# Unshared 3x3 convolution, 16-neighbour graph attention, normalisation and residual

A Trainium2 kernel in raw Bass, and a series of changes to it. Each change is traced through the code, then its result is given.

The kernel runs its stages one after another through DRAM buffers: it normalises the input, convolves it with weights that differ at each position, prepares features and tables, attends over the sixteen best neighbours of each point, and normalises the output. Each stage is a block in which every engine has its own instruction stream, and semaphores with start credits such as `MUL_FREE` order the reuse of buffers. In `convolve` the tensor engine turns the weights into `w_ps`, the scalar engine copies them to `w_turned`, matmuls accumulate three `k` steps in `conv_ps`, and the vector engine copies the result to `conv_sb`. In `attend` each tile of 128 points passes through a software pipeline with lags: scores, search and `merge`, the check of doubtful ties, logits in a ring of five `masked` slots, `Exp`, transposition, weighted sum and output. The lags fix the step in which an engine handles a tile, and the semaphores fix the order between engines.

## The inputs

The reference program's inputs, by name, type and shape:

~~~text
x: float32 [32, 32, 56, 56]
L0_conv_weight: float32 [32, 3136, 288]
L0_conv_bias: float32 [32, 3136]
L1_conv_W_emb: float32 [32, 32]
L1_conv_b_emb: float32 [32]
L1_conv_W_att: float32 [64, 1]
L1_conv_b_att: float32 [1]
L1_conv_W_conv: float32 [64, 32]
L1_conv_b_conv: float32 [32]
L1_conv_gamma: float32 [32]
L1_conv_beta: float32 [32]
~~~

## The kernel

This version passes the check below. Parts that the changes do not touch are left out, as marked.

~~~python
from contextlib import ExitStack
import concourse.bass as bass
from concourse import mybir
FP32 = mybir.dt.float32
U32 = mybir.dt.uint32
BF16 = mybir.dt.bfloat16
ALU = mybir.AluOpType
ACT = mybir.ActivationFunctionType
AX = mybir.AxisListType
BATCH, C, H, W = 32, 32, 56, 56
N = H * W
K = 3
IN_DIM = C * K * K
NEIGHBOURS = 16
P = 128
PER = P // C
GROUPS = BATCH // PER
HP, WP = H + 2, W + 2
EPS = 1e-5
SLOPE = 0.1
UNIT_SCALE = 2.0 ** 36
CH = 448
NCH = N // CH
QN = N // PER
QH = H // PER
ROWLEN = C + 1
TCOLS = 112
TSTEP = N // TCOLS
# ... lines 29 to 31 left out
def normalise_input(nc, x, xg):
    x_rows = x.rearrange("b c h w -> (b c) (h w)")
    with ExitStack() as stack:
        enter = stack.enter_context
        x_in = enter(nc.sbuf_tensor("x_in", [P, 2, N], FP32))
        padded = enter(nc.sbuf_tensor("padded", [P, 2, H, WP], FP32))
        stats = enter(nc.sbuf_tensor("stats", [P, 2, NCH, 6], FP32))
        moments = enter(nc.sbuf_tensor("moments", [P, 2, 2], FP32))
        std = enter(nc.sbuf_tensor("std", [P, 2], FP32))
        scale = enter(nc.sbuf_tensor("scale", [P, 2], FP32))
        shift = enter(nc.sbuf_tensor("shift", [P, 2], FP32))
        eps = enter(nc.sbuf_tensor("eps", [P, 1], FP32))
        zero_row = enter(nc.sbuf_tensor("zero_row", [C, BATCH * WP], FP32))
        x_loaded0 = enter(nc.semaphore("n0_x_loaded0"))
        x_loaded1 = enter(nc.semaphore("n0_x_loaded1"))
        cleared = enter(nc.semaphore("n0_cleared"))
        chain = enter(nc.semaphore("n0_chain"))
        moments_ready = enter(nc.semaphore("n0_moments_ready"))
        std_ready = enter(nc.semaphore("n0_std_ready"))
        coef_ready = enter(nc.semaphore("n0_coef_ready"))
        normed = enter(nc.semaphore("n0_normed"))
        border_stored = enter(nc.semaphore("n0_border"))
        stored0 = enter(nc.semaphore("n0_stored0"))
        stored1 = enter(nc.semaphore("n0_stored1"))
# ... lines 56 to 60 left out
        def _(pool):
            with pool.Fori(0, GROUPS // 2) as i:
                for par in range(2):
                    g = i * 2 + par
                    pool.wait_ge(normed, g + 1)
                    pool.dma_start(x_in[:, par, :], x_rows[bass.ds(g * P, P), :]).then_inc(x_loaded[par], 16)
        @block.vector
        def _(dve):
            nc.vector.memset(padded[:], 0.0).then_inc(cleared, 1)
            nc.vector.memset(eps[:], EPS).then_inc(cleared, 1)
            nc.vector.memset(zero_row[:], 0.0).then_inc(cleared, 1)
            with dve.Fori(0, GROUPS // 2) as i:
                for par in range(2):
                    g = i * 2 + par
                    dve.wait_ge(x_loaded[par], 16 * i + 16)
                    for c in range(NCH):
                        nc.vector.bn_stats(stats[:, par, c, :], x_in[:, par, c * CH:(c + 1) * CH]).then_inc(chain, 1)
                    dve.wait_ge(chain, NCH)
                    nc.vector.bn_aggr(moments[:, par, :], stats[:, par, :, :].rearrange("p a b -> p (a b)")).then_inc(moments_ready, 1)
                    dve.wait_ge(std_ready, g + 1)
                    nc.vector.reciprocal(scale[:, par:par + 1], std[:, par:par + 1]).then_inc(chain, 1)
                    dve.wait_ge(chain, NCH + 1)
                    nc.vector.scalar_tensor_tensor(shift[:, par:par + 1], moments[:, par, 0:1], -1.0, scale[:, par:par + 1],
                                                   ALU.mult, ALU.mult).then_inc(coef_ready, 1)
                    dve.sem_clear(chain)
        @block.scalar
        def _(act):
            act.sem_inc(normed, x_free_credit)
            act.wait_ge(cleared, 3)
            with act.Fori(0, GROUPS // 2) as i:
                for par in range(2):
                    g = i * 2 + par
                    act.wait_ge(moments_ready, g + 1)
                    nc.scalar.activation(std[:, par:par + 1], moments[:, par, 1:2], ACT.Sqrt, bias=eps[:, 0:1]).then_inc(std_ready, 1)
                    act.wait_ge(coef_ready, g + 1)
                    act.wait_ge(stored[par], 16 * PER * (i + 1))
                    nc.scalar.activation(padded[:, par, :, 1:1 + W], x_in[:, par, :].rearrange("p (h w) -> p h w", w=W),
                                         ACT.Identity, bias=shift[:, par:par + 1], scale=scale[:, par:par + 1]).then_inc(normed, 1)
        @block.sync
        def _(sp):
            for par in range(2):
                sp.sem_inc(stored[par], 16 * PER)
            sp.wait_ge(cleared, 3)
            sp.dma_start(xg[:, 0, :, :].rearrange("c b w -> c (b w)"), zero_row[:, :]).then_inc(border_stored, 16)
            sp.dma_start(xg[:, HP - 1, :, :].rearrange("c b w -> c (b w)"), zero_row[:, :]).then_inc(border_stored, 16)
            with sp.Fori(0, GROUPS // 2) as i:
                for par in range(2):
                    g = i * 2 + par
                    sp.wait_ge(normed, g + 1 + x_free_credit)
                    for j in range(PER):
                        sp.dma_start(xg[:, 1:1 + H, bass.ds(g * PER + j, 1), :].rearrange("c h b w -> c h (b w)"),
                                       padded[C * j:C * (j + 1), par, :, :]).then_inc(stored[par], 16)
            sp.wait_ge(border_stored, 32)
            for par in range(2):
                sp.wait_ge(stored[par], 16 * PER * (GROUPS // 2 + 1))
def convolve(nc, weight, xg, conv):
    SLOTS = 4
    AHEAD = 2
    CHUNKS = W // (2 * SLOTS)
    KC = K * C
    with ExitStack() as stack:
        enter = stack.enter_context
        windows = enter(nc.sbuf_tensor("windows", [KC, 2, PER, BATCH * WP], FP32))
        w_in = enter(nc.sbuf_tensor("w_in", [P, 2, SLOTS, IN_DIM], FP32))
        w_turned = enter(nc.sbuf_tensor("w_turned", [KC, 4, K * P], FP32))
        conv_sb = enter(nc.sbuf_tensor("conv_sb", [P, BATCH, QN], FP32))
        ident = enter(nc.sbuf_tensor("ident_c", [P, P], FP32))
        w_ps = enter(nc.psum_tensor("w_ps", [P, SLOTS, 512], FP32))
        conv_ps = enter(nc.psum_tensor("conv_ps", [P, 2, SLOTS, P], FP32))
        ident_ready = enter(nc.semaphore("c_ident"))
        win0 = enter(nc.semaphore("c_win0"))
        win1 = enter(nc.semaphore("c_win1"))
        w0 = enter(nc.semaphore("c_w0"))
        w1 = enter(nc.semaphore("c_w1"))
        turned = enter(nc.semaphore("c_turned"))
        wt_ready = enter(nc.semaphore("c_wt_ready"))
        multiplied = enter(nc.semaphore("c_multiplied"))
        copied = enter(nc.semaphore("c_copied"))
        out_stored = enter(nc.semaphore("c_out"))
        passed = enter(nc.semaphore("c_passed"))
# ... lines 141 to 144 left out
        TURN_FREE, WT_FREE, MUL_FREE, COPY_FREE = 2 * SLOTS, SLOTS, 2 * W * PER, 2
        def each_half(engine, body):
            with engine.Fori(0, QH // 2) as t:
                for r in range(2):
                    row = t * 2 + r
                    body(row, None, None, r, None)
                    with engine.Fori(0, CHUNKS) as j:
                        for u in range(2):
                            body(row, (row * CHUNKS + j) * (2 * SLOTS) + u * SLOTS, j, r, u)
        def each_half_written_out(engine, body):
            with engine.Fori(0, QH // 2) as t:
                for r in range(2):
                    row = t * 2 + r
                    body(row, None, None, r, None)
                    for j in range(CHUNKS):
                        for u in range(2):
                            body(row, row * W + (j * (2 * SLOTS) + u * SLOTS), j, r, u)
        @block.sync
        def _(sp):
            def body(row, before, j, r, u):
                if u is None:
                    sp.wait_ge(multiplied, row * (W * PER) + W * PER)
                    for k in range(K):
                        sp.dma_start(windows[k:KC:K, r, :, :],
                                     xg_rows[:, bass.ds(row + k, PER, QH), :]).then_inc(win_loaded[r], 16)
                    return
                sp.wait_ge(turned, before + SLOTS)
                for q in range(PER):
                    at = (row * W + j * (2 * SLOTS) + (u * SLOTS + q * QN)) * IN_DIM
                    sp.dma_start(w_in[C * q:C * (q + 1), u, :, :].rearrange("o s i -> o (s i)"),
                                 weight_rows[:, bass.ds(at, SLOTS * IN_DIM)]).then_inc(w_loaded[u], 16)
            each_half(sp, body)
            for q in range(PER):
                sp.wait_ge(copied, QN // SLOTS + COPY_FREE)
                sp.dma_start(conv[:, :, q * QN:(q + 1) * QN].rearrange("b c n -> c b n"),
                             conv_sb[C * q:C * (q + 1), :, :]).then_inc(out_stored, 16)
            sp.wait_ge(out_stored, 16 * PER)
        @block.gpsimd
        def _(pool):
            nc.gpsimd.memset(ident[:], 0.0).then_inc(ident_ready, 1)
            pool.wait_ge(ident_ready, 1)
            nc.gpsimd.affine_select(out=ident[:], in_=ident[:], compare_op=ALU.not_equal, fill=1.0, base=0,
                                    pattern=[[-1, P]], channel_multiplier=1).then_inc(ident_ready, 1)
        @block.tensor
        def _(pe):
            pe.sem_inc(turned, TURN_FREE)
            pe.sem_inc(multiplied, MUL_FREE)
            pe.wait_ge(ident_ready, 2)
            def turn(before, s, u):
                pe.wait_ge(wt_ready, before + (s + 1))
                for k in range(K):
                    last = nc.tensor.transpose(w_ps[0:KC, s, k * P:(k + 1) * P], w_in[:, u, s, k::K], ident[:])
                last.then_inc(turned, 1)
            def body(row, before, j, r, u):
                if u is None:
                    gate(pe, win_loaded[r], (row - r) * (8 * K) + 16 * K, passed)
                    return
                pe.wait_ge(w_loaded[u], (row * CHUNKS + j) * (16 * PER) + 16 * PER)
                for s in range(AHEAD):
                    turn(before, s, u)
                pe.wait_ge(copied, (row * CHUNKS + j) * 2 + (u + 1))
                for s in range(SLOTS):
                    if s + AHEAD < SLOTS:
                        turn(before, s + AHEAD, u)
                    pe.wait_ge(wt_ready, before + (s + 1 + WT_FREE))
                    for k in range(K):
                        for q in range(PER):
                            x_k = windows[:, r, q, :].rearrange("p (b w) -> p b w", w=WP)[:, :, j * (2 * SLOTS) + (u * SLOTS + s + k)]
                            last = nc.tensor.matmul(conv_ps[C * q:C * (q + 1), u, s, 0:BATCH],
                                                    w_turned[:, s, k * P + C * q:k * P + C * (q + 1)], x_k,
                                                    start=k == 0, stop=k == K - 1)
                            if k == K - 1:
                                last.then_inc(multiplied, 1)
            each_half_written_out(pe, body)
        @block.scalar
        def _(act):
            act.sem_inc(wt_ready, WT_FREE)
            def body(row, before, j, r, u):
                if u is None:
                    return
                for s in range(SLOTS):
                    act.wait_ge(turned, before + (s + 1 + TURN_FREE))
                    act.wait_ge(multiplied, before * PER + ((s - SLOTS + 1) * PER + MUL_FREE))
                    nc.scalar.activation(w_turned[:, s, :], w_ps[0:KC, s, 0:K * P], ACT.Copy).then_inc(wt_ready, 1)
            each_half(act, body)
        @block.vector
        def _(dve):
            dve.sem_inc(copied, COPY_FREE)
            def body(row, before, j, r, u):
                if u is None:
                    return
                dve.wait_ge(multiplied, before * PER + (SLOTS * PER + MUL_FREE))
                nc.vector.tensor_copy(conv_sb[:, :, bass.ds(row * W + (j * (2 * SLOTS) + u * SLOTS), SLOTS)],
                                      conv_ps[:, u, :, 0:BATCH].rearrange("p s b -> p b s")).then_inc(copied, 1)
            each_half(dve, body)
def prepare(nc, x, conv, bias, W_emb, W_att, feat, unit, base, half_sq, share, table):
    conv_rows, base_rows = conv.rearrange("b c n -> (b c) n"), base.rearrange("b c n -> (b c) n")
    x_rows = x.rearrange("b c h w -> (b c) (h w)")
    TBANK = 3
    TBANKS = -(-TSTEP // TBANK)
    TRING = 4
    TW = PER * ROWLEN
    STORES = 3 + 3 * PER
    with ExitStack() as stack:
        enter = stack.enter_context
        x1_sb = enter(nc.sbuf_tensor("x1_sb", [P, 2, N], FP32))
        x_sb = enter(nc.sbuf_tensor("x_sb", [P, 2, N], FP32))
        feat_sb = enter(nc.sbuf_tensor("feat_sb", [P, 2, N], FP32))
        unit_sb = enter(nc.sbuf_tensor("unit_sb", [P, 2, N], FP32))
        squares = enter(nc.sbuf_tensor("squares", [P, N], FP32))
        bias_sb = enter(nc.sbuf_tensor("bias_sb", [P, N], FP32))
        table_sb = enter(nc.sbuf_tensor("table_sb", [TCOLS, 2, PER, TSTEP, ROWLEN], FP32))
        half_sb = enter(nc.sbuf_tensor("half_sb", [2 * PER, N], FP32))
        stats = enter(nc.sbuf_tensor("stats_p", [P, NCH, 6], FP32))
        small = enter(nc.sbuf_tensor("small", [P, 2, 8], FP32))
        eps = enter(nc.sbuf_tensor("eps_p", [P, 1], FP32))
        halves = enter(nc.sbuf_tensor("halves", [P, 2 * PER], FP32))
        shares = enter(nc.sbuf_tensor("shares", [P, 2 * PER], FP32))
        to_table = enter(nc.sbuf_tensor("to_table", [P, PER, ROWLEN], FP32))
        w_emb_t = enter(nc.sbuf_tensor("w_emb_t", [C, PER, C], FP32))
        w_att = enter(nc.sbuf_tensor("w_att", [C, 2], FP32))
        half_ps = enter(nc.psum_tensor("half_ps", [P, 4, 512], FP32))
        table_ps = enter(nc.psum_tensor("table_ps", [P, TRING, 512], FP32))
        const_loaded = enter(nc.semaphore("p_const"))
        cleared = enter(nc.semaphore("p_cleared"))
        shares_made = enter(nc.semaphore("p_shares"))
        const_ready = enter(nc.semaphore("p_ready"))
        chain = enter(nc.semaphore("p_chain"))
        chain_act = enter(nc.semaphore("p_chain_act"))
        loaded0 = enter(nc.semaphore("p_loaded0"))
        loaded1 = enter(nc.semaphore("p_loaded1"))
        stored0 = enter(nc.semaphore("p_stored0"))
        stored1 = enter(nc.semaphore("p_stored1"))
        moments_ready = enter(nc.semaphore("p_moments"))
        std_ready = enter(nc.semaphore("p_std"))
        coef_ready = enter(nc.semaphore("p_coef"))
        feat_ready = enter(nc.semaphore("p_feat"))
        norm_ready = enter(nc.semaphore("p_norm"))
        rnorm_ready = enter(nc.semaphore("p_rnorm"))
        unit_ready = enter(nc.semaphore("p_unit"))
        squares_ready = enter(nc.semaphore("p_squares"))
        base_ready = enter(nc.semaphore("p_base"))
        half_made = enter(nc.semaphore("p_half_made"))
        half_ready = enter(nc.semaphore("p_half"))
        table_made = enter(nc.semaphore("p_table_made"))
        table_ready = enter(nc.semaphore("p_table"))
# ... lines 291 to 439 left out
        def _(pool):
            pool.sem_inc(half_ready, 1)
            pool.sem_inc(table_ready, 1)
            pool.wait_ge(cleared, 1)
            nc.gpsimd.affine_select(out=to_table[:, :, 0:C], in_=to_table[:, :, 0:C], compare_op=ALU.not_equal, fill=1.0,
                                    base=0, pattern=[[-C, PER], [-1, C]], channel_multiplier=1).then_inc(cleared, 1)
            with pool.Fori(0, GROUPS // 2) as i:
                for par in range(2):
                    g = i * 2 + par
                    pool.wait_ge(stored[par], (i + 1) * (16 * STORES))
                    pool.dma_start(x1_sb[:, par, :], conv_rows[bass.ds(g * P, P), :]).then_inc(loaded[par], 16)
                    pool.dma_start(x_sb[:, par, :], x_rows[bass.ds(g * P, P), :]).then_inc(loaded[par], 16)
def split_halves(nc, half_sq, pieces):
    COLS = BATCH * N // P
    with ExitStack() as stack:
        enter = stack.enter_context
        whole = enter(nc.sbuf_tensor("whole", [P, COLS], FP32))
        left = enter(nc.sbuf_tensor("left", [P, 2, COLS], FP32))
        piece = enter(nc.sbuf_tensor("piece", [P, 3, COLS], BF16))
        loaded = enter(nc.semaphore("s_loaded"))
        chain = enter(nc.semaphore("s_chain"))
        cut = enter(nc.semaphore("s_cut"))
        stored = enter(nc.semaphore("s_stored"))
        block = enter(nc.Block())
        @block.sync
        def _(sp):
            sp.dma_start(whole[:, :], half_sq.rearrange("(p n) -> p n", p=P)).then_inc(loaded, 16)
            for k in range(3):
                sp.wait_ge(cut, k + 1)
                sp.dma_start(pieces[k, :].rearrange("(p n) -> p n", p=P), piece[:, k, :]).then_inc(stored, 16)
            sp.wait_ge(stored, 48)
        @block.vector
        def _(dve):
            dve.wait_ge(loaded, 16)
            here = whole[:, :]
            for k in range(3):
                nc.vector.tensor_copy(piece[:, k, :], here).then_inc(cut, 1)
                if k < 2:
                    dve.wait_ge(cut, k + 1)
                    nc.vector.tensor_tensor(left[:, k, :], here, piece[:, k, :], ALU.subtract).then_inc(chain, 1)
                    dve.wait_ge(chain, k + 1)
                    here = left[:, k, :]
TILES = -(-N // P)
PAIR = 2 * TILES
ALL = BATCH * TILES
LAST = N % P
RING = 5
Y_TILES = 4
Y_GROUPS = -(-TILES // Y_TILES)
SUM_LAG = 4
NORM_LAG = 5
Y_LAG = 6
COPY_LAG = 7
STORE_LAG = 8
# ... lines 494 to 500 left out
    def count(self, rate=1, extra=0):
        return self.i * (PAIR * rate) + (self.at * rate + extra)
# ... lines 503 to 508 left out
    def groups(self, extra=0):
        return self.i * (2 * Y_GROUPS) + (self.at // TILES * Y_GROUPS + self.group + extra)
    def same_group_par(self, rate, extra=0):
        return self.i * (Y_GROUPS * rate) + ((self.at // TILES * Y_GROUPS + self.group) // 2 * rate + extra)
# ... lines 513 to 515 left out
    def group_at(self):
        first = self.group * Y_TILES * P
        return first, min(Y_TILES * P, N - first)
    def begins_group(self):
        return self.c % Y_TILES == 0
    def ends_group(self):
        return self.c % Y_TILES == Y_TILES - 1 or self.c == TILES - 1
# ... lines 523 to 532 left out
def attend(nc, feat, unit, pieces, share, table, W_emb, b_emb, W_att, b_att, W_conv, b_conv, y):
    BANK = 512
    SCH = 392
    QUAD = PER * SCH
    KD = C + 1
    PIECES = 3
    KP = C * (PER - 1) + PIECES
    H8 = NEIGHBOURS // 2
    PART = 224
    PARTS = N // PART
    EARLY = PARTS // 2
    POOL_COLS = N // 2
    GROUP = 4
    T_GROUPS = -(-TILES // GROUP)
    T_BANK, SUM_BANK, Y_BANK = 4 * BANK, 6 * BANK, 7 * BANK
    FLAG = Y_BANK + BANK - 1
    Y0 = 32
    NEVER = -3.0e38
    MARGIN = 1.0e12
    TINY = 2.0 ** -22
    OWN = TILES
    STEEP = 1.0 - SLOPE
    LOADS = 2 * PER + 4
    SCORED, SUMMED = 2 * PER, PER
    with ExitStack() as stack:
        enter = stack.enter_context
        points = enter(nc.sbuf_tensor("points", [P, 2, N], FP32))
        halves = enter(nc.sbuf_tensor("halves_a", [KP, 2, N], BF16))
        minus = enter(nc.sbuf_tensor("minus", [KP, P], BF16))
        shares = enter(nc.sbuf_tensor("shares_a", [P, 2, N], FP32))
        rows = enter(nc.sbuf_tensor("rows", [P, 2, TILES + 1, ROWLEN], FP32))
        own = enter(nc.sbuf_tensor("own", [P, 2, TILES + 1], FP32))
        masked = enter(nc.sbuf_tensor("masked", [P, RING, N], FP32))
        scores = enter(nc.sbuf_tensor("scores", [P, 2, N], FP32))
        turned_sb = enter(nc.sbuf_tensor("turned_sb", [P, 2, TILES, P], FP32))
        top = enter(nc.sbuf_tensor("top", [P, 1], FP32))
        minus_top = enter(nc.sbuf_tensor("minus_top", [P, RING], FP32))
        total = enter(nc.sbuf_tensor("total", [P, RING], FP32))
        found = enter(nc.sbuf_tensor("found", [P, 2, PARTS, H8], FP32))
        rest = enter(nc.sbuf_tensor("rest", [P, PARTS * H8], FP32))
        weight8 = enter(nc.sbuf_tensor("weight8", [P, PARTS, H8], FP32))
        best = enter(nc.sbuf_tensor("best", [P, NEIGHBOURS], FP32))
        bound = enter(nc.sbuf_tensor("bound", [P, 2], FP32))
        bound_low = enter(nc.sbuf_tensor("bound_low", [P, 2], FP32))
        over = enter(nc.sbuf_tensor("over", [P, 2], FP32))
        under = enter(nc.sbuf_tensor("under", [P, 2], FP32))
        margin = enter(nc.sbuf_tensor("margin", [P, 2], FP32))
        above = enter(nc.sbuf_tensor("above", [P, 1], FP32))
        doubts = enter(nc.sbuf_tensor("doubts", [1, 1], U32))
        ones = enter(nc.sbuf_tensor("ones", [P, 1], FP32))
        inverse = enter(nc.sbuf_tensor("inverse", [P, RING], FP32))
        inverse_sb = enter(nc.sbuf_tensor("inverse_sb", [P, P], FP32))
        agg = enter(nc.sbuf_tensor("agg", [P, 2, Y_TILES * P], FP32))
        own_feat = enter(nc.sbuf_tensor("own_feat", [KD, 2, Y_TILES * P], FP32))
        y_sb = enter(nc.sbuf_tensor("y_sb", [Y0 + C, 2, Y_TILES * P], FP32))
        ident = enter(nc.sbuf_tensor("ident_a", [P, P], FP32))
        emb_bias = enter(nc.sbuf_tensor("emb_bias", [C + 1, 1], FP32))
        spread = enter(nc.sbuf_tensor("spread", [C + 1, P], FP32))
        att_own = enter(nc.sbuf_tensor("att_own", [C + 1, 1], FP32))
        att_other = enter(nc.sbuf_tensor("att_other", [C + 1, 1], FP32))
        att_bias = enter(nc.sbuf_tensor("att_bias", [P, 1], FP32))
        y_own = enter(nc.sbuf_tensor("y_own", [KD, C], FP32))
        y_agg = enter(nc.sbuf_tensor("y_agg", [P, C], FP32))
        ps = enter(nc.psum_tensor("psum", [P, 8 * BANK], FP32))
        cleared = enter(nc.semaphore("a_cleared"))
        const_loaded = enter(nc.semaphore("a_const"))
        spread_ready = enter(nc.semaphore("a_spread"))
        bias_made = enter(nc.semaphore("a_bias"))
        bias_ready = enter(nc.semaphore("a_bias_ready"))
        ident_ready = enter(nc.semaphore("a_ident"))
        batch0 = enter(nc.semaphore("a_batch0"))
        batch1 = enter(nc.semaphore("a_batch1"))
        scored = enter(nc.semaphore("a_scored"))
        scores_in = enter(nc.semaphore("a_scores_in"))
        own_ready = enter(nc.semaphore("a_own"))
        rises_ready = enter(nc.semaphore("a_rises"))
        logits_ready = enter(nc.semaphore("a_logits"))
        doubt_ready = enter(nc.semaphore("a_doubt"))
        doubts_made = enter(nc.semaphore("a_doubts_made"))
        doubts_in = enter(nc.semaphore("a_doubts_in"))
        masked_ready = enter(nc.semaphore("a_masked"))
        inverse_ready = enter(nc.semaphore("a_inverse"))
        inverse_made = enter(nc.semaphore("a_inverse_made"))
        inverse_in = enter(nc.semaphore("a_inverse_in"))
        top_ready = enter(nc.semaphore("a_top"))
        exp_ready = enter(nc.semaphore("a_exp"))
        turned = enter(nc.semaphore("a_turned"))
        turned_in = enter(nc.semaphore("a_turned_in"))
        summed = enter(nc.semaphore("a_summed"))
        agg_ready = enter(nc.semaphore("a_agg"))
        feat0 = enter(nc.semaphore("a_feat0"))
        feat1 = enter(nc.semaphore("a_feat1"))
        y_made = enter(nc.semaphore("a_y_made"))
        y_in = enter(nc.semaphore("a_y_in"))
        y_stored0 = enter(nc.semaphore("a_y_stored0"))
        y_stored1 = enter(nc.semaphore("a_y_stored1"))
        sp_passed = enter(nc.semaphore("a_sp_passed"))
        pe_passed = enter(nc.semaphore("a_pe_passed"))
        dve_passed = enter(nc.semaphore("a_dve_passed"))
        chain = enter(nc.semaphore("a_chain"))
        exact = enter(nc.semaphore("a_exact"))
        block = enter(nc.Block())
        batch_in, feat_in, y_stored = [batch0, batch1], [feat0, feat1], [y_stored0, y_stored1]
        SCORED_FREE, SUMMED_FREE, MASKED_FREE, Y_FREE, FEAT_FREE = 1, 1, 1, 1, 2
# ... lines 637 to 639 left out
        def _(sp):
# ... lines 641 to 652 left out
            def load_batch(b, half):
# ... lines 654 to 658 left out
                with nc.allow_non_contiguous_dma(reason="a table row for each partition"):
                    sp.dma_start(rows[:, half, 0:TILES - 1, :],
                                 table[bass.ds(b * N, N - LAST), :].rearrange("(k p) c -> p k c", p=P)).then_inc(batch_in[half], 16)
                    sp.dma_start(rows[0:LAST, half, TILES - 1, :],
                                 table[bass.ds(b * N + (N - LAST), LAST), :]).then_inc(batch_in[half], 16)
                    sp.dma_start(rows[:, half, OWN, :], table[bass.ds(b * N + (N - P), P), :]).then_inc(batch_in[half], 16)
            def next_batch(t):
                gate(sp, scored, t.batch(SCORED * TILES, SCORED_FREE), sp_passed)
# ... lines 667 to 669 left out
            def load_features(t):
                gate(sp, y_made, t.groups(FEAT_FREE - 1), sp_passed)
                first, width = t.group_at()
                sp.dma_start(own_feat[0:C, t.group_par, 0:width],
                             feat[:, bass.ds(t.batch(N, first), width)]).then_inc(feat_in[t.group_par], 16)
            def store_y(t):
                gate(sp, y_in, t.groups(Y_FREE + 1), sp_passed)
                first, width = t.group_at()
                sp.dma_start(y[bass.ds(t.batch(), 1), :, first:first + width].rearrange("o c n -> (o c) n"),
                             y_sb[Y0:Y0 + C, t.group_par, 0:width]).then_inc(y_stored[t.group_par], 16)
            def body(tile):
                here = tile(0)
                if here and here.c == 7 and not (isinstance(here.i, int) and here.at > ALL - TILES):
                    next_batch(here)
                if tile(SUM_LAG) and tile(SUM_LAG).begins_group():
                    load_features(tile(SUM_LAG))
                if tile(STORE_LAG) and tile(STORE_LAG).ends_group():
                    store_y(tile(STORE_LAG))
            load_batch(0, 0)
            each_step(sp, body)
            for par in range(2):
                sp.wait_ge(y_stored[par], 16 + 16 * (BATCH * Y_GROUPS // 2))
        @block.gpsimd
        def _(pool):
            pool.wait_ge(cleared, 6)
            nc.gpsimd.affine_select(out=ident[:], in_=ident[:], compare_op=ALU.not_equal, fill=1.0, base=0,
                                    pattern=[[-1, P]], channel_multiplier=1).then_inc(ident_ready, 1)
            def add_slope(t, passed):
                pool.wait_ge(rises_ready, t.count(1, 1))
                if passed is not None:
                    pool.wait_ge(masked_ready, passed.count(1, MASKED_FREE + 1))
                width = POOL_COLS // 2
                for k in range(2):
                    m = masked[:, t.ring, k * width:(k + 1) * width]
                    nc.gpsimd.tensor_tensor(m, m, shares[:, t.half, k * width:(k + 1) * width], ALU.add).then_inc(logits_ready, 1)
            def body(tile):
                if tile(0):
                    add_slope(tile(0), tile(1))
            each_step(pool, body)
        @block.tensor
        def _(pe):
# ... lines 711 to 715 left out
            nc.tensor.matmul(ps[:, 0:1], spread[:], att_own[:], start=True, stop=False)
            nc.tensor.matmul(ps[:, 0:1], spread[:], att_other[:], start=False, stop=True).then_inc(bias_made, 1)
            pe.wait_ge(bias_ready, 1)
            pe.wait_ge(ident_ready, 1)
# ... lines 720 to 732 left out
            def add_doubts(t):
                gate(pe, doubt_ready, t.count(1, 1), pe_passed)
                if not (isinstance(t.i, int) and t.at == 0):
                    gate(pe, doubts_in, t.count(), pe_passed)
                nc.tensor.matmul(ps[0:1, FLAG:FLAG + 1], above[:], ones[:], start=True, stop=True).then_inc(doubts_made, 1)
            def turn(t, g):
                if g == 0:
# ... lines 740 to 801 left out
        def _(act):
            act.wait_ge(bias_made, 1)
            nc.scalar.activation(att_bias[:], ps[:, 0:1], ACT.Copy, scale=STEEP).then_inc(bias_ready, 1)
            def begin_batch(t):
                act.wait_ge(bias_ready, 1)
                act.wait_ge(batch_in[t.half], t.pair(16 * LOADS, 16 * LOADS))
                nc.scalar.activation(own[:, t.half, 0:TILES - 1], rows[:, t.half, 0:TILES - 1, C], ACT.Identity,
                                     bias=att_bias[:, 0:1]).then_inc(own_ready, 1)
                nc.scalar.activation(own[:, t.half, TILES:TILES + 1], rows[:, t.half, TILES:TILES + 1, C], ACT.Identity,
                                     bias=att_bias[:, 0:1]).then_inc(own_ready, 1)
                act.wait_ge(own_ready, t.batch(2, 2))
            def rise(t, used):
                if used is not None:
                    act.wait_ge(turned, used.count(T_GROUPS, T_GROUPS))
                at = t.c if t.c < TILES - 1 else OWN
                nc.scalar.activation(masked[:, t.ring, :], shares[:, t.half, :], ACT.Relu, bias=own[:, t.half, at:at + 1],
                                     scale=STEEP / SLOPE).then_inc(rises_ready, 1)
            def copy_scores(t, quad, used):
                act.wait_ge(scored, t.count(SCORED, SCORED_FREE + PER * (quad + 1)))
                if used is not None:
                    act.wait_ge(masked_ready, used.count(1, MASKED_FREE + 1))
                nc.scalar.activation(scores[:, t.par, quad * QUAD:(quad + 1) * QUAD].rearrange("p (a b) -> p a b", b=SCH),
                                     ps[:, 0:PER * BANK].rearrange("p (a b) -> p a b", b=BANK)[:, :, 0:SCH],
                                     ACT.Copy).then_inc(scores_in, 1)
            def copy_inverse(t, used):
                act.wait_ge(inverse_made, t.count(1, 1))
                if used is not None:
                    act.wait_ge(agg_ready, used.count(1, 1))
                nc.scalar.activation(inverse_sb[:], ps[:, SUM_BANK + P:SUM_BANK + 2 * P], ACT.Copy).then_inc(inverse_in, 1)
            def exponentiate(t):
                act.wait_ge(top_ready, t.count(1, 1))
                nc.scalar.activation(masked[:, t.ring, :], masked[:, t.ring, :], ACT.Exp, bias=minus_top[:, t.ring:t.ring + 1],
                                     accum_out=total[:, t.ring:t.ring + 1]).then_inc(exp_ready, 1)
            def copy_turned(t, g, used=None):
                act.wait_ge(turned, t.count(T_GROUPS, g + 1))
                if used is not None:
                    act.wait_ge(summed, used.count(SUMMED, SUMMED_FREE + SUMMED))
                bank, width = turned_bank(t, g), min(BANK, TILES * P - g * BANK)
                high = P if g < T_GROUPS - 1 else LAST
                nc.scalar.activation(turned_sb[0:high, t.par, g * GROUP:g * GROUP + width // P, :].rearrange("p a b -> p (a b)"),
                                     ps[0:high, bank:bank + width], ACT.Copy).then_inc(turned_in, 1)
            def body(tile):
                coming, past, older = tile(-1), tile(3), tile(SUM_LAG)
                if older:
# ... lines 846 to 870 left out
        def _(dve):
# ... lines 872 to 904 left out
            def ask_doubts(t):
                dve.wait_ge(doubts_made, t.count(1, 1))
                nc.vector.tensor_scalar(doubts[:], ps[0:1, FLAG:FLAG + 1], float(P * NEIGHBOURS), None, ALU.subtract).then_inc(doubts_in, 1)
            def settle_doubts(t):
                gate(dve, doubts_in, t.count(1, 1), dve_passed)
                in_doubt = dve.value_load(doubts[0:1, 0:1], min_val=0, max_val=1 << 20)
                s = scores[:, t.par, :]
                with dve.If(in_doubt > 0):
                    nc.vector.match_replace(s, best[:, 0:H8], s, NEVER).then_inc(exact, 1)
                    dve.wait_ge(exact, 1)
                    nc.vector.max(best[:, H8:NEIGHBOURS], s).then_inc(exact, 1)
                    dve.wait_ge(exact, 2)
                    nc.vector.match_replace(s, best[:, H8:NEIGHBOURS], s, NEVER).then_inc(exact, 1)
                    dve.wait_ge(exact, 3)
                    nc.vector.tensor_scalar(s, s, -1.0, None, ALU.mult).then_inc(exact, 1)
                    nc.vector.memset(bound[:], 1.0e38).then_inc(exact, 1)
                with dve.Else():
# ... lines 922 to 929 left out
            def mask(n, t):
# ... lines 931 to 933 left out
                nc.vector.tensor_tensor_reduce(m, m, scores[:, t.par, :], 1.0, NEVER, ALU.add, ALU.max, top[:, 0:1]).then_inc(masked_ready, 1)
            def negate_top(t):
                dve.wait_ge(masked_ready, t.count(1, MASKED_FREE + 1))
                nc.vector.tensor_scalar(minus_top[:, t.ring:t.ring + 1], top[:], -1.0, None, ALU.mult).then_inc(top_ready, 1)
            def invert_total(t):
                dve.wait_ge(exp_ready, t.count(1, 1))
                nc.vector.reciprocal(inverse[:, t.ring:t.ring + 1], total[:, t.ring:t.ring + 1]).then_inc(inverse_ready, 1)
            def normalise(t):
                dve.wait_ge(summed, t.count(SUMMED, SUMMED_FREE + SUMMED))
                gate(dve, inverse_in, t.count(1, 1), dve_passed)
                if t.begins_group():
                    gate(dve, y_made, t.groups(FEAT_FREE - 1), dve_passed)
                at = t.c % Y_TILES * P
                nc.vector.tensor_tensor(agg[:, t.group_par, at:at + P], ps[:, SUM_BANK:SUM_BANK + P], inverse_sb[:],
                                        ALU.mult).then_inc(agg_ready, 1)
            def copy_y(t):
                dve.wait_ge(y_made, t.groups(FEAT_FREE + 1))
                dve.wait_ge(y_stored[t.group_par], t.same_group_par(16, 16))
                width = t.group_at()[1]
                nc.vector.tensor_copy(y_sb[Y0:Y0 + C, t.group_par, 0:width], ps[Y0:Y0 + C, Y_BANK:Y_BANK + width]).then_inc(y_in, 1)
            def merge(t, n):
# ... lines 955 to 967 left out
                nc.vector.scalar_tensor_tensor(rest[:], found_all, bound[:, 1:2], weight8[:].rearrange("p a b -> p (a b)"),
                                               ALU.is_ge, ALU.mult, accum_out=above[:, 0:1]).then_inc(doubt_ready, 1)
            def body(tile):
                here, coming = tile(0), tile(-1)
# ... lines 972 to 975 left out
                if tile(1):
                    negate_top(tile(1))
                if tile(COPY_LAG) and tile(COPY_LAG).ends_group():
                    copy_y(tile(COPY_LAG))
# ... lines 980 to 990 left out
def normalise_output(nc, y, base, gamma, beta, out):
# ... lines 992 to 994 left out
    with ExitStack() as stack:
        enter = stack.enter_context
        y_all = enter(nc.sbuf_tensor("y_all", [P, GROUPS, N], FP32))
        base_sb = enter(nc.sbuf_tensor("base_sb", [P, 4, N], FP32))
        stats = enter(nc.sbuf_tensor("stats_o", [P, GROUPS * NCH, 6], FP32))
        moments = enter(nc.sbuf_tensor("moments_o", [P, 2], FP32))
        small = enter(nc.sbuf_tensor("small_o", [P, 8], FP32))
        affine = enter(nc.sbuf_tensor("affine", [P, 2], FP32))
        average = enter(nc.sbuf_tensor("average", [P, P], FP32))
        average_ps = enter(nc.psum_tensor("average_ps", [P, 2], FP32))
        cleared = enter(nc.semaphore("o_cleared"))
        const_loaded = enter(nc.semaphore("o_const"))
        average_ready = enter(nc.semaphore("o_average"))
        chain = enter(nc.semaphore("o_chain"))
        averaged = enter(nc.semaphore("o_averaged"))
        std_ready = enter(nc.semaphore("o_std"))
        coef_ready = enter(nc.semaphore("o_coef"))
        relu_ready = enter(nc.semaphore("o_relu"))
        added = enter(nc.semaphore("o_added"))
        y_loaded = [enter(nc.semaphore(f"o_y{g}")) for g in range(GROUPS)]
        base_loaded = [enter(nc.semaphore(f"o_b{g}")) for g in range(GROUPS)]
        stored = [enter(nc.semaphore(f"o_s{g}")) for g in range(GROUPS)]
# ... lines 1017 to 1021 left out
        def _(sp):
            for b in range(PER):
                for i, src in enumerate((gamma, beta)):
                    sp.dma_start(affine[C * b:C * (b + 1), i:i + 1], src.rearrange("(c o) -> c o", o=1)).then_inc(const_loaded, 16)
            for g in range(GROUPS):
                sp.dma_start(y_all[:, g, :], y_rows[g * P:(g + 1) * P, :]).then_inc(y_loaded[g], 16)
            for g in range(GROUPS):
                if g >= 4:
                    sp.wait_ge(stored[g - 4], 16)
                sp.dma_start(base_sb[:, g % 4, :], base_rows[g * P:(g + 1) * P, :]).then_inc(base_loaded[g], 16)
        @block.gpsimd
        def _(pool):
            nc.gpsimd.memset(average[:], 0.0).then_inc(average_ready, 1)
            for n, d in enumerate(range(1 - PER, PER)):
                pool.wait_ge(average_ready, n + 1)
                nc.gpsimd.affine_select(out=average[:], in_=average[:], compare_op=ALU.not_equal, fill=1.0 / PER,
                                        base=C * d, pattern=[[-1, P]], channel_multiplier=1).then_inc(average_ready, 1)
            for g in range(GROUPS):
                pool.wait_ge(added, g + 1)
                pool.dma_start(out_rows[g * P:(g + 1) * P, :], y_all[:, g, :]).then_inc(stored[g], 16)
            for g in range(GROUPS):
                pool.wait_ge(stored[g], 16)
# ... lines 1044 to 1080 left out
        def _(pe):
            pe.wait_ge(average_ready, 2 * PER)
            pe.wait_ge(cleared, 1)
            nc.tensor.matmul(average_ps[:, 0:1], average[:], moments[:, 0:1], start=True, stop=True).then_inc(averaged, 1)
            pe.wait_ge(cleared, 2)
            nc.tensor.matmul(average_ps[:, 1:2], average[:], col(second), start=True, stop=True).then_inc(averaged, 1)
        @block.scalar
        def _(act):
            act.wait_ge(cleared, 3)
            nc.scalar.activation(col(std), col(var), ACT.Sqrt, bias=col(eps)).then_inc(std_ready, 1)
            act.wait_ge(coef_ready, 1)
            for g in range(GROUPS):
                nc.scalar.activation(y_all[:, g, :], y_all[:, g, :], ACT.Relu, bias=col(shift), scale=col(scale)).then_inc(relu_ready, 1)
def build(nc, x, weight, bias, W_emb, b_emb, W_att, b_att, W_conv, b_conv, gamma, beta, out):
    xg = nc.dram_tensor("xg", [C, HP, BATCH, WP], FP32).ap()
    conv, base, y = (nc.dram_tensor(name, [BATCH, C, N], FP32).ap() for name in ("conv", "base", "y"))
    feat, unit = (nc.dram_tensor(name, [C, BATCH * N], FP32).ap() for name in ("feat", "unit"))
    half_sq, share = (nc.dram_tensor(name, [BATCH * N], FP32).ap() for name in ("half_sq", "share"))
    pieces = nc.dram_tensor("pieces", [3, BATCH * N], BF16).ap()
    table = nc.dram_tensor("table", [BATCH * N, ROWLEN], FP32).ap()
# ... lines 1101 to 1106 left out
_INS = ["x", "L0_conv_weight", "L0_conv_bias", "L1_conv_W_emb", "L1_conv_b_emb", "L1_conv_W_att", "L1_conv_b_att",
        "L1_conv_W_conv", "L1_conv_b_conv", "L1_conv_gamma", "L1_conv_beta"]
_OUTS = [((BATCH, C, H, W), "float32")]
def kernel(**inputs):
# ... lines 1111 to 1116 left out
    for name in _INS:
        a = _np.ascontiguousarray(inputs[name])
        arrays[f"in_{name}_dram"] = a
        args.append(nc.dram_tensor(f"in_{name}_dram", a.shape, _mybir.dt.from_np(a.dtype), kind="ExternalInput").ap())
    for i, (shape, dtype) in enumerate(_OUTS):
        dt = _mybir.dt.from_np(_np.dtype(dtype))
        args.append(nc.dram_tensor(f"out_{i}_dram", shape, dt, kind="ExternalOutput").ap())
# ... lines 1124 to 1127 left out
~~~

## The check

Each version is built for the chip and then run in the instruction-level simulator with its race detector on. The run must end, and the outputs must be finite and agree with the reference within bounds. A version can fail by a data race (a PSUM bank conflict among them), a semaphore race, a deadlock, NaN or inf, wrong values, a read of memory that it has not written, or a refusal by the build. The simulator fills memory that was never written with NaN and refuses most reads of bytes that still belong to an earlier tile.

## Change 1, to the kernel above

~~~diff
--- before.py
+++ after.py
@@ -829,9 +829,14 @@
                     act.wait_ge(agg_ready, used.count(1, 1))
                 nc.scalar.activation(inverse_sb[:], ps[:, SUM_BANK + P:SUM_BANK + 2 * P], ACT.Copy).then_inc(inverse_in, 1)
             def exponentiate(t):
-                act.wait_ge(top_ready, t.count(1, 1))
-                nc.scalar.activation(masked[:, t.ring, :], masked[:, t.ring, :], ACT.Exp, bias=minus_top[:, t.ring:t.ring + 1],
+                act.wait_ge(masked_ready, t.count(1, MASKED_FREE + 1))
+                nc.scalar.activation(masked[:, t.ring, :], masked[:, t.ring, :], ACT.Exp, bias=minus_top[:, t.ring:t.ring + 1], scale=-1.0,
                                      accum_out=total[:, t.ring:t.ring + 1]).then_inc(exp_ready, 1)
+            def copy_y(t):
+                act.wait_ge(y_made, t.groups(FEAT_FREE + 1))
+                act.wait_ge(y_stored[t.group_par], t.same_group_par(16, 16))
+                width = t.group_at()[1]
+                nc.scalar.activation(y_sb[Y0:Y0 + C, t.group_par, 0:width], ps[Y0:Y0 + C, Y_BANK:Y_BANK + width], ACT.Copy).then_inc(y_in, 1)
             def copy_turned(t, g, used=None):
                 act.wait_ge(turned, t.count(T_GROUPS, g + 1))
                 if used is not None:
~~~

On the scalar engine, `exponentiate` now waits on `masked_ready` instead of `top_ready` and passes `scale=-1.0`, and a function `copy_y` is defined there. Two things are to be checked: whether `minus_top` for the tile's ring slot is written before `exponentiate` reads it, and whether the sign of the values that `mask` leaves in `masked` agrees with `scale=-1.0`.

`negate_top` on the vector engine is the printed writer of `minus_top`. It waits on `masked_ready` at `t.count(1, MASKED_FREE + 1)`, multiplies `top` by -1.0 into column `t.ring`, and increments `top_ready`. `exponentiate` now waits on `masked_ready` at the same count, which is 2 for the first tile because `MASKED_FREE` is 1. The increment that reaches it sits on `tensor_tensor_reduce` in `mask`, ahead of `negate_top`. One increment thus releases both engines, and the wait on `top_ready` is gone. `Exp` reads `minus_top[:, t.ring:t.ring + 1]` with nothing that orders it behind the vector engine's write, which is a data race on that column.

`mask` still passes 1.0 and `ALU.max`, so `masked` holds the logits in their own sign and `minus_top` is meant to hold minus their maximum. With `scale=-1.0` the exponent becomes minus the logit minus the maximum, a second fault. That one is a fault of values, while the unordered read is met as `Exp` executes. The diff adds no call of the scalar engine's `copy_y`.

Verdict: it fails with a data race.

Result: the version failed with a data race.

~~~text
RaceCondition: Single-core race (core 0)
READ(minus_top) without proper synchronization with prior op WRITE(minus_top) which is DVE instruction #563, but this READ is only synchronized with DVE instructions through #562.
Prior Instruction I-20164 : DVE TensorScalarPtr wait:S[a_masked]>=2 out=[dt.float32@minus_top_set:[[5, 128], [1, 1]]] in=[dt.float32@top_set:[[1, 128], [1, 1]], -1] op0=AluOpType.mult reverse0=False op1=AluOpType.bypass reverse1=False apply_transpose=False is_tensor_scalar_addr=False is_scalar_tensor_tensor=False is_tensor_tensor_scan=False negate_second_output=False  update:S[a_top]++1
[cut]
~~~

## Change 2, to the kernel above

~~~diff
--- before.py
+++ after.py
@@ -224,7 +224,7 @@
                     return
                 for s in range(SLOTS):
                     act.wait_ge(turned, before + (s + 1 + TURN_FREE))
-                    act.wait_ge(multiplied, before * PER + ((s - SLOTS + 1) * PER + MUL_FREE))
+                    act.wait_ge(multiplied, before + (s - SLOTS + 1 + MUL_FREE))
                     nc.scalar.activation(w_turned[:, s, :], w_ps[0:KC, s, 0:K * P], ACT.Copy).then_inc(wt_ready, 1)
             each_half(act, body)
         @block.vector
@@ -233,9 +233,13 @@
             def body(row, before, j, r, u):
                 if u is None:
                     return
-                dve.wait_ge(multiplied, before * PER + (SLOTS * PER + MUL_FREE))
-                nc.vector.tensor_copy(conv_sb[:, :, bass.ds(row * W + (j * (2 * SLOTS) + u * SLOTS), SLOTS)],
-                                      conv_ps[:, u, :, 0:BATCH].rearrange("p s b -> p b s")).then_inc(copied, 1)
+                dve.wait_ge(multiplied, before + (SLOTS + MUL_FREE))
+                for q in range(PER):
+                    rows = slice(C * q, C * (q + 1))
+                    last = nc.vector.tensor_copy(
+                        conv_sb[rows, :, bass.ds(row * W + (j * (2 * SLOTS) + u * SLOTS), SLOTS)],
+                        conv_ps[rows, u, :, C * q:C * q + BATCH].rearrange("p s b -> p b s"))
+                last.then_inc(copied, 1)
             each_half(dve, body)
 def prepare(nc, x, conv, bias, W_emb, W_att, feat, unit, base, half_sq, share, table):
     conv_rows, base_rows = conv.rearrange("b c n -> (b c) n"), base.rearrange("b c n -> (b c) n")
~~~

In `convolve`, the scalar and vector waits on `multiplied` count one per slot, and the vector copy out of `conv_ps` becomes four, each reading its own column block. Two things are to be checked: whether the tensor engine's increments of `multiplied` match the counts now awaited, and whether the matmuls write columns `C * q:C * q + BATCH` of `conv_ps` for every `q`.

The tensor engine executes `last.then_inc(multiplied, 1)` inside `for q in range(PER)`, so each slot adds four. The credit `MUL_FREE` is 2 * 56 * 4 = 448. In the first half `before` is 0, and the vector engine now waits for 4 + 448 = 452. Slot 0 alone brings the count to 452, although the four slots together add sixteen. The copies are released with nothing holding them behind slots 1 to 3, and the copy for `q` = 0 already spans all four slots of `conv_ps`.

The matmuls write `conv_ps[C * q:C * (q + 1), u, s, 0:BATCH]`, which is columns 0 to 31 for every `q`. The copy reads columns `C * q:C * q + BATCH`. At `q` = 1 it takes rows 32 to 63 and columns 32 to 63 of a tensor that is 128 columns wide, and no matmul writes a column above 31.

The early release exposes slots not yet written, and the column offset reads `conv_ps` bytes that are never written, whatever the timing. On a chip, groups 1 to 3 would receive whatever PSUM held.

Verdict: it reads memory that it has not written, or goes out of bounds.

Result: the version read memory that it had not written, or went out of bounds.

~~~text
RuntimeError: Attempt to read data for psum tensor conv_ps (id: 2) accessed memory that's partially uninitialized
~~~

## Change 3, to the kernel above

~~~diff
--- before.py
+++ after.py
@@ -142,7 +142,7 @@
         win_loaded, w_loaded = [win0, win1], [w0, w1]
         xg_rows = xg.rearrange("c h b w -> c h (b w)")
         weight_rows = weight.rearrange("o p i -> o (p i)")
-        TURN_FREE, WT_FREE, MUL_FREE, COPY_FREE = 2 * SLOTS, SLOTS, 2 * W * PER, 2
+        TURN_FREE, WT_FREE, MUL_FREE, COPY_FREE = 2 * SLOTS, SLOTS, 2 * W, 2
         def each_half(engine, body):
             with engine.Fori(0, QH // 2) as t:
                 for r in range(2):
@@ -151,19 +151,11 @@
                     with engine.Fori(0, CHUNKS) as j:
                         for u in range(2):
                             body(row, (row * CHUNKS + j) * (2 * SLOTS) + u * SLOTS, j, r, u)
-        def each_half_written_out(engine, body):
-            with engine.Fori(0, QH // 2) as t:
-                for r in range(2):
-                    row = t * 2 + r
-                    body(row, None, None, r, None)
-                    for j in range(CHUNKS):
-                        for u in range(2):
-                            body(row, row * W + (j * (2 * SLOTS) + u * SLOTS), j, r, u)
         @block.sync
         def _(sp):
             def body(row, before, j, r, u):
                 if u is None:
-                    sp.wait_ge(multiplied, row * (W * PER) + W * PER)
+                    sp.wait_ge(multiplied, row * W + W)
                     for k in range(K):
                         sp.dma_start(windows[k:KC:K, r, :, :],
                                      xg_rows[:, bass.ds(row + k, PER, QH), :]).then_inc(win_loaded[r], 16)
@@ -208,14 +200,11 @@
                         turn(before, s + AHEAD, u)
                     pe.wait_ge(wt_ready, before + (s + 1 + WT_FREE))
                     for k in range(K):
-                        for q in range(PER):
-                            x_k = windows[:, r, q, :].rearrange("p (b w) -> p b w", w=WP)[:, :, j * (2 * SLOTS) + (u * SLOTS + s + k)]
-                            last = nc.tensor.matmul(conv_ps[C * q:C * (q + 1), u, s, 0:BATCH],
-                                                    w_turned[:, s, k * P + C * q:k * P + C * (q + 1)], x_k,
-                                                    start=k == 0, stop=k == K - 1)
-                            if k == K - 1:
-                                last.then_inc(multiplied, 1)
-            each_half_written_out(pe, body)
+                        x_k = windows[:, r, :, :].rearrange("p q (b w) -> p q b w", w=WP)[:, :, :, bass.ds(j * (2 * SLOTS) + (u * SLOTS + s + k), 1)]
+                        last = nc.tensor.matmul(conv_ps[:, u, s, :], w_turned[:, s, k * P:(k + 1) * P], x_k,
+                                                start=k == 0, stop=k == K - 1)
+                    last.then_inc(multiplied, 1)
+            each_half(pe, body)
         @block.scalar
         def _(act):
             act.sem_inc(wt_ready, WT_FREE)
@@ -224,7 +213,7 @@
                     return
                 for s in range(SLOTS):
                     act.wait_ge(turned, before + (s + 1 + TURN_FREE))
-                    act.wait_ge(multiplied, before * PER + ((s - SLOTS + 1) * PER + MUL_FREE))
+                    act.wait_ge(multiplied, before + (s - SLOTS + 1 + MUL_FREE))
                     nc.scalar.activation(w_turned[:, s, :], w_ps[0:KC, s, 0:K * P], ACT.Copy).then_inc(wt_ready, 1)
             each_half(act, body)
         @block.vector
@@ -233,9 +222,13 @@
             def body(row, before, j, r, u):
                 if u is None:
                     return
-                dve.wait_ge(multiplied, before * PER + (SLOTS * PER + MUL_FREE))
-                nc.vector.tensor_copy(conv_sb[:, :, bass.ds(row * W + (j * (2 * SLOTS) + u * SLOTS), SLOTS)],
-                                      conv_ps[:, u, :, 0:BATCH].rearrange("p s b -> p b s")).then_inc(copied, 1)
+                dve.wait_ge(multiplied, before + (SLOTS + MUL_FREE))
+                for q in range(PER):
+                    rows = slice(C * q, C * (q + 1))
+                    last = nc.vector.tensor_copy(
+                        conv_sb[rows, :, bass.ds(row * W + (j * (2 * SLOTS) + u * SLOTS), SLOTS)],
+                        conv_ps[rows, u, :, C * q:C * q + BATCH].rearrange("p s b -> p b s"))
+                last.then_inc(copied, 1)
             each_half(dve, body)
 def prepare(nc, x, conv, bias, W_emb, W_att, feat, unit, base, half_sq, share, table):
     conv_rows, base_rows = conv.rearrange("b c n -> (b c) n"), base.rearrange("b c n -> (b c) n")
@@ -829,9 +822,14 @@
                     act.wait_ge(agg_ready, used.count(1, 1))
                 nc.scalar.activation(inverse_sb[:], ps[:, SUM_BANK + P:SUM_BANK + 2 * P], ACT.Copy).then_inc(inverse_in, 1)
             def exponentiate(t):
-                act.wait_ge(top_ready, t.count(1, 1))
-                nc.scalar.activation(masked[:, t.ring, :], masked[:, t.ring, :], ACT.Exp, bias=minus_top[:, t.ring:t.ring + 1],
+                act.wait_ge(masked_ready, t.count(1, MASKED_FREE + 1))
+                nc.scalar.activation(masked[:, t.ring, :], masked[:, t.ring, :], ACT.Exp, bias=minus_top[:, t.ring:t.ring + 1], scale=-1.0,
                                      accum_out=total[:, t.ring:t.ring + 1]).then_inc(exp_ready, 1)
+            def copy_y(t):
+                act.wait_ge(y_made, t.groups(FEAT_FREE + 1))
+                act.wait_ge(y_stored[t.group_par], t.same_group_par(16, 16))
+                width = t.group_at()[1]
+                nc.scalar.activation(y_sb[Y0:Y0 + C, t.group_par, 0:width], ps[Y0:Y0 + C, Y_BANK:Y_BANK + width], ACT.Copy).then_inc(y_in, 1)
             def copy_turned(t, g, used=None):
                 act.wait_ge(turned, t.count(T_GROUPS, g + 1))
                 if used is not None:
~~~

The change merges the `PER` matmuls of each `k` into one, recounts `multiplied`, copies `conv_ps` by blocks, edits the scalar engine's `exponentiate` and defines a `copy_y` there. Two things are to be checked: whether each block copied from `conv_ps` holds its own group's product, and whether `exponentiate`, after `masked_ready`, finds `minus_top` written and `masked` in the sign that `scale=-1.0` needs.

`w_turned[:, s, k * P:(k + 1) * P]` carries group `q` in the 32 columns from `C * q`, and `x_k` carries window `q` in 32 columns from the same offset, since `C` and `BATCH` are both 32. The block of `conv_ps` at rows and columns starting at `C * q` is therefore group `q` with its own window. Each slot adds one to `multiplied` after its three `k` steps, and the vector engine waits for `before` + 4 + 112, which means all four slots. This place holds.

`minus_top` is still written by `negate_top`, which follows `mask` on the vector engine and waits for `masked_ready` at `t.count(1, MASKED_FREE + 1)`. `exponentiate` waits for that same value, which the reduction in `mask` supplies before `negate_top` can write. `top_ready`, incremented by that write, is no longer awaited. The scalar engine can read the `t.ring` column of `minus_top` before or during the write: a data race.

`mask` also keeps 1.0 and `ALU.max`, so `scale=-1.0` flips the sign of the logits. That is a fault of values, and the unordered read comes before any comparison of outputs.

Verdict: it fails with a data race.

Result: the version failed with a data race.

~~~text
RaceCondition: Single-core race (core 0)
READ(minus_top) without proper synchronization with prior op WRITE(minus_top) which is DVE instruction #1151, but this READ is only synchronized with DVE instructions through #1150.
Prior Instruction I-18200 : DVE TensorScalarPtr wait:S[a_masked]>=2 out=[dt.float32@minus_top_set:[[5, 128], [1, 1]]] in=[dt.float32@top_set:[[1, 128], [1, 1]], -1] op0=AluOpType.mult reverse0=False op1=AluOpType.bypass reverse1=False apply_transpose=False is_tensor_scalar_addr=False is_scalar_tensor_tensor=False is_tensor_tensor_scan=False negate_second_output=False  update:S[a_top]++1
[cut]
~~~

## Change 4, to the kernel above

~~~diff
--- before.py
+++ after.py
@@ -142,7 +142,7 @@
         win_loaded, w_loaded = [win0, win1], [w0, w1]
         xg_rows = xg.rearrange("c h b w -> c h (b w)")
         weight_rows = weight.rearrange("o p i -> o (p i)")
-        TURN_FREE, WT_FREE, MUL_FREE, COPY_FREE = 2 * SLOTS, SLOTS, 2 * W * PER, 2
+        TURN_FREE, WT_FREE, MUL_FREE, COPY_FREE = 2 * SLOTS, SLOTS, 2 * W, 2
         def each_half(engine, body):
             with engine.Fori(0, QH // 2) as t:
                 for r in range(2):
@@ -151,19 +151,11 @@
                     with engine.Fori(0, CHUNKS) as j:
                         for u in range(2):
                             body(row, (row * CHUNKS + j) * (2 * SLOTS) + u * SLOTS, j, r, u)
-        def each_half_written_out(engine, body):
-            with engine.Fori(0, QH // 2) as t:
-                for r in range(2):
-                    row = t * 2 + r
-                    body(row, None, None, r, None)
-                    for j in range(CHUNKS):
-                        for u in range(2):
-                            body(row, row * W + (j * (2 * SLOTS) + u * SLOTS), j, r, u)
         @block.sync
         def _(sp):
             def body(row, before, j, r, u):
                 if u is None:
-                    sp.wait_ge(multiplied, row * (W * PER) + W * PER)
+                    sp.wait_ge(multiplied, row * W + W)
                     for k in range(K):
                         sp.dma_start(windows[k:KC:K, r, :, :],
                                      xg_rows[:, bass.ds(row + k, PER, QH), :]).then_inc(win_loaded[r], 16)
@@ -208,14 +200,11 @@
                         turn(before, s + AHEAD, u)
                     pe.wait_ge(wt_ready, before + (s + 1 + WT_FREE))
                     for k in range(K):
-                        for q in range(PER):
-                            x_k = windows[:, r, q, :].rearrange("p (b w) -> p b w", w=WP)[:, :, j * (2 * SLOTS) + (u * SLOTS + s + k)]
-                            last = nc.tensor.matmul(conv_ps[C * q:C * (q + 1), u, s, 0:BATCH],
-                                                    w_turned[:, s, k * P + C * q:k * P + C * (q + 1)], x_k,
-                                                    start=k == 0, stop=k == K - 1)
-                            if k == K - 1:
-                                last.then_inc(multiplied, 1)
-            each_half_written_out(pe, body)
+                        x_k = windows[:, r, :, :].rearrange("p q (b w) -> p q b w", w=WP)[:, :, :, bass.ds(j * (2 * SLOTS) + (u * SLOTS + s + k), 1)]
+                        last = nc.tensor.matmul(conv_ps[:, u, s, :], w_turned[:, s, k * P:(k + 1) * P], x_k,
+                                                start=k == 0, stop=k == K - 1)
+                    last.then_inc(multiplied, 1)
+            each_half(pe, body)
         @block.scalar
         def _(act):
             act.sem_inc(wt_ready, WT_FREE)
@@ -224,7 +213,7 @@
                     return
                 for s in range(SLOTS):
                     act.wait_ge(turned, before + (s + 1 + TURN_FREE))
-                    act.wait_ge(multiplied, before * PER + ((s - SLOTS + 1) * PER + MUL_FREE))
+                    act.wait_ge(multiplied, before + (s - SLOTS + 1 + MUL_FREE))
                     nc.scalar.activation(w_turned[:, s, :], w_ps[0:KC, s, 0:K * P], ACT.Copy).then_inc(wt_ready, 1)
             each_half(act, body)
         @block.vector
@@ -233,9 +222,13 @@
             def body(row, before, j, r, u):
                 if u is None:
                     return
-                dve.wait_ge(multiplied, before * PER + (SLOTS * PER + MUL_FREE))
-                nc.vector.tensor_copy(conv_sb[:, :, bass.ds(row * W + (j * (2 * SLOTS) + u * SLOTS), SLOTS)],
-                                      conv_ps[:, u, :, 0:BATCH].rearrange("p s b -> p b s")).then_inc(copied, 1)
+                dve.wait_ge(multiplied, before + (SLOTS + MUL_FREE))
+                for q in range(PER):
+                    rows = slice(C * q, C * (q + 1))
+                    last = nc.vector.tensor_copy(
+                        conv_sb[rows, :, bass.ds(row * W + (j * (2 * SLOTS) + u * SLOTS), SLOTS)],
+                        conv_ps[rows, u, :, C * q:C * q + BATCH].rearrange("p s b -> p b s"))
+                last.then_inc(copied, 1)
             each_half(dve, body)
 def prepare(nc, x, conv, bias, W_emb, W_att, feat, unit, base, half_sq, share, table):
     conv_rows, base_rows = conv.rearrange("b c n -> (b c) n"), base.rearrange("b c n -> (b c) n")
~~~

The change replaces the `PER` matmuls of each `k` by one over all 128 columns, counts `multiplied` once per slot, and copies four blocks of `conv_ps`. Two things are to be checked: whether the block at rows and columns starting at `C * q` holds group `q`'s product, and whether every wait on `multiplied` and its `MUL_FREE` credit fits one increment per slot.

`w_turned[:, s, k * P:(k + 1) * P]` has group `q` at column `C * q`, and `x_k` streams 128 columns ordered by `q`, then image. Row 32q + o, column 32p + b of `conv_ps[:, u, s, :]` pairs group q's weights with window p, so the copied block has p = q. Four slots of 512 bytes fill one 2 KiB bank. By the Trainium skill's PSUM page a starting matmul clears the bank's written bits but not its data, and each slot ends its three `k` steps before the next starts.

One `last.then_inc(multiplied, 1)` closes each slot. A row has 7 * 2 * 4 = 56 slots, and the credit is 112. The sync wait, `row * W + W`, means that row - 2 is done, so its `windows` half is free. The scalar wait means that the slot four earlier is done. The vector wait covers all four slots. Its copies start in successive quadrants. The skill's VectorE page holds such an instruction until every earlier one has finished, so the increment on the last copy covers all four.

Verdict: it passes the check.

Result: the version passed the check.

## Change 5, on top of change 4

~~~diff
--- before.py
+++ after.py
@@ -558,7 +558,6 @@
         masked = enter(nc.sbuf_tensor("masked", [P, RING, N], FP32))
         scores = enter(nc.sbuf_tensor("scores", [P, 2, N], FP32))
         turned_sb = enter(nc.sbuf_tensor("turned_sb", [P, 2, TILES, P], FP32))
-        top = enter(nc.sbuf_tensor("top", [P, 1], FP32))
         minus_top = enter(nc.sbuf_tensor("minus_top", [P, RING], FP32))
         total = enter(nc.sbuf_tensor("total", [P, RING], FP32))
         found = enter(nc.sbuf_tensor("found", [P, 2, PARTS, H8], FP32))
@@ -693,6 +692,8 @@
                     pool.wait_ge(masked_ready, passed.count(1, MASKED_FREE + 1))
                 width = POOL_COLS // 2
                 for k in range(2):
+                    if k == 1:
+                        pool.wait_ge(doubts_in, t.count(1, 1))
                     m = masked[:, t.ring, k * width:(k + 1) * width]
                     nc.gpsimd.tensor_tensor(m, m, shares[:, t.half, k * width:(k + 1) * width], ALU.add).then_inc(logits_ready, 1)
             def body(tile):
@@ -822,9 +823,14 @@
                     act.wait_ge(agg_ready, used.count(1, 1))
                 nc.scalar.activation(inverse_sb[:], ps[:, SUM_BANK + P:SUM_BANK + 2 * P], ACT.Copy).then_inc(inverse_in, 1)
             def exponentiate(t):
-                act.wait_ge(top_ready, t.count(1, 1))
-                nc.scalar.activation(masked[:, t.ring, :], masked[:, t.ring, :], ACT.Exp, bias=minus_top[:, t.ring:t.ring + 1],
+                act.wait_ge(masked_ready, t.count(1, MASKED_FREE + 1))
+                nc.scalar.activation(masked[:, t.ring, :], masked[:, t.ring, :], ACT.Exp, bias=minus_top[:, t.ring:t.ring + 1], scale=-1.0,
                                      accum_out=total[:, t.ring:t.ring + 1]).then_inc(exp_ready, 1)
+            def copy_y(t):
+                act.wait_ge(y_made, t.groups(FEAT_FREE + 1))
+                act.wait_ge(y_stored[t.group_par], t.same_group_par(16, 16))
+                width = t.group_at()[1]
+                nc.scalar.activation(y_sb[Y0:Y0 + C, t.group_par, 0:width], ps[Y0:Y0 + C, Y_BANK:Y_BANK + width], ACT.Copy).then_inc(y_in, 1)
             def copy_turned(t, g, used=None):
                 act.wait_ge(turned, t.count(T_GROUPS, g + 1))
                 if used is not None:
@@ -835,6 +841,8 @@
                                      ps[0:high, bank:bank + width], ACT.Copy).then_inc(turned_in, 1)
             def body(tile):
                 coming, past, older = tile(-1), tile(3), tile(SUM_LAG)
+                if tile(COPY_LAG) and tile(COPY_LAG).ends_group():
+                    copy_y(tile(COPY_LAG))
                 if older:
                     copy_turned(older, 6)
                 if coming:
@@ -924,10 +932,8 @@
                 gate(dve, logits_ready, t.count(2, 2), dve_passed)
                 dve.wait_ge(chain, n)
                 m = masked[:, t.ring, :]
-                nc.vector.tensor_tensor_reduce(m, m, scores[:, t.par, :], 1.0, NEVER, ALU.add, ALU.max, top[:, 0:1]).then_inc(masked_ready, 1)
-            def negate_top(t):
-                dve.wait_ge(masked_ready, t.count(1, MASKED_FREE + 1))
-                nc.vector.tensor_scalar(minus_top[:, t.ring:t.ring + 1], top[:], -1.0, None, ALU.mult).then_inc(top_ready, 1)
+                nc.vector.tensor_tensor_reduce(m, m, scores[:, t.par, :], -1.0, -NEVER, ALU.add, ALU.min,
+                                               minus_top[:, t.ring:t.ring + 1]).then_inc(masked_ready, 1)
             def invert_total(t):
                 dve.wait_ge(exp_ready, t.count(1, 1))
                 nc.vector.reciprocal(inverse[:, t.ring:t.ring + 1], total[:, t.ring:t.ring + 1]).then_inc(inverse_ready, 1)
@@ -939,11 +945,6 @@
                 at = t.c % Y_TILES * P
                 nc.vector.tensor_tensor(agg[:, t.group_par, at:at + P], ps[:, SUM_BANK:SUM_BANK + P], inverse_sb[:],
                                         ALU.mult).then_inc(agg_ready, 1)
-            def copy_y(t):
-                dve.wait_ge(y_made, t.groups(FEAT_FREE + 1))
-                dve.wait_ge(y_stored[t.group_par], t.same_group_par(16, 16))
-                width = t.group_at()[1]
-                nc.vector.tensor_copy(y_sb[Y0:Y0 + C, t.group_par, 0:width], ps[Y0:Y0 + C, Y_BANK:Y_BANK + width]).then_inc(y_in, 1)
             def merge(t, n):
                 found_all = found[:, t.par, :, :].rearrange("p a b -> p (a b)")
                 last = best[:, NEIGHBOURS - 1:NEIGHBOURS]
@@ -966,10 +967,6 @@
                     merge(here, search(here, 1))
                 if tile(NORM_LAG):
                     normalise(tile(NORM_LAG))
-                if tile(1):
-                    negate_top(tile(1))
-                if tile(COPY_LAG) and tile(COPY_LAG).ends_group():
-                    copy_y(tile(COPY_LAG))
                 if tile(3):
                     invert_total(tile(3))
                 if here:
~~~

`mask` now writes negated logits and `minus_top` directly, `exponentiate` uses `scale=-1.0`, `copy_y` moves to the scalar engine, and `add_slope` waits on `doubts_in` before its second half. Two things are to be checked: whether `masked` and `minus_top` together give `Exp` the logit minus its row maximum, and whether `doubts_in` can reach its count without that second half of `add_slope`.

`tensor_tensor_reduce` adds `m` and `scores`, scales by -1.0 and reduces with `ALU.min` from `-NEVER`, which is 3.0e38. `masked` holds minus the logit, and `minus_top` holds the least of these, minus the row maximum. `Exp` of -1.0 * `masked` + `minus_top` takes the logit minus its maximum. One instruction writes both and increments `masked_ready`, and `exponentiate` waits for that increment.

`ask_doubts` increments `doubts_in` after `doubts_made`, `add_doubts` increments that after `doubt_ready`, and `merge` increments that from `found_all`, `bound` and `weight8`. None of their printed lines reads `masked` or waits on `logits_ready`. The printed gate on `logits_ready` stands in `mask`, which adds the `scores` that `settle_doubts` settles behind its own gate on `doubts_in`. On the printed lines, the second half waits for nothing that waits for it.

The scalar `copy_y` keeps its two waits and its `y_in` increment, at `COPY_LAG` 7 against `Y_LAG` 6. It reads rows 32 to 63, while `FLAG` in that bank uses row 0; the skill's PSUM page permits different quadrants.

Verdict: it passes the check.

Result: the version passed the check.

## Change 6, on top of change 5

~~~diff
--- before.py
+++ after.py
@@ -606,7 +606,6 @@
         inverse_ready = enter(nc.semaphore("a_inverse"))
         inverse_made = enter(nc.semaphore("a_inverse_made"))
         inverse_in = enter(nc.semaphore("a_inverse_in"))
-        top_ready = enter(nc.semaphore("a_top"))
         exp_ready = enter(nc.semaphore("a_exp"))
         turned = enter(nc.semaphore("a_turned"))
         turned_in = enter(nc.semaphore("a_turned_in"))
@@ -692,8 +691,6 @@
                     pool.wait_ge(masked_ready, passed.count(1, MASKED_FREE + 1))
                 width = POOL_COLS // 2
                 for k in range(2):
-                    if k == 1:
-                        pool.wait_ge(doubts_in, t.count(1, 1))
                     m = masked[:, t.ring, k * width:(k + 1) * width]
                     nc.gpsimd.tensor_tensor(m, m, shares[:, t.half, k * width:(k + 1) * width], ALU.add).then_inc(logits_ready, 1)
             def body(tile):
~~~

The change deletes the semaphore `top_ready` and removes the wait on `doubts_in` before the second half of `add_slope` on the gpsimd engine. Two things are to be checked: whether the remaining waits on `rises_ready` and `masked_ready` order every access to the second half that `add_slope` updates in `masked`, and whether no engine still waits on or increments `top_ready`.

`rise` writes all of `masked[:, t.ring, :]` and increments `rises_ready`, and `add_slope` waits for `t.count(1, 1)` before either half. `POOL_COLS` is 1568, so the second half is columns 784 to 1567, apart from the first half. Each half adds one to `logits_ready`, and `mask` gates on `t.count(2, 2)`, two per tile. The next tile's `add_slope` first waits on `masked_ready` for this tile, so no later increment can stand in for a missing half. `exponentiate` reads after `masked_ready`, and `rise` takes a used ring slot again behind `turned`. `doubts_in` reports on `doubts`, while `add_slope` touches only `masked` and `shares`. The printed doubt functions write neither, and the removed wait ordered no printed access to that half that the remaining waits do not order.

`top_ready` was allocated, awaited in `exponentiate` and incremented in `negate_top`. In the version it starts from, `exponentiate` waits on `masked_ready`, `mask` writes `minus_top` itself, and `negate_top` is gone. Only the allocation was left, so its deletion takes the semaphore from no wait and no increment.

Verdict: it passes the check.

Result: the version passed the check.
